# A change to a kernel

A Trainium2 kernel in raw Bass. Each change is traced through the code before it is run; then its result is given, and at the end why.

## The kernel

This version passes the check below. Lines that stand in the diff are not repeated here, as marked.

~~~python
import concourse.bass as bass
from concourse import mybir
from contextlib import ExitStack
def dlrm_tower(nc, dense_ctx, ids, tables, W_top1, b_top1, W_top2, b_top2, W_top3, y_out):
    f32, f32r, i32 = mybir.dt.float32, mybir.dt.float32r, mybir.dt.int32
    ALU = mybir.AluOpType
    ACT = mybir.ActivationFunctionType
    P = 128
    B, F = ids.shape
    D = tables[0].shape[1]
    CTX = dense_ctx.shape[1]
    H1, H2 = W_top2.shape
# ... lines 13 to 34 stand in the diff
        return divmod(f, CI)
    def quad_features(q):
# ... lines 37 to 75 stand in the diff
        ident_zeroed = sem("ident_zeroed")
        ident_ready = sem("ident_ready")
        pads_ready = sem("pads_ready")
        rows_landed = [sem(f"rows_landed{i}") for i in range(RING)]
        w_landed = [sem(f"w_landed{i}") for i in range(STAGE // PER_DMA)]
        pairs_zeroed = sem("pairs_zeroed")
        pairs_loaded = sem("pairs_loaded")
        w_hi_ready = sem("w_hi_ready")
        w_lo_ready = sem("w_lo_ready")
        small_loaded = sem("small_loaded")
        transposed = sem("transposed")
        e_hi_ready = sem("e_hi_ready")
        e_lo_ready = sem("e_lo_ready")
        gram_done = sem("gram_done")
# ... lines 90 to 96 stand in the diff
        x_lo_ready = sem("x_lo_ready")
        wp_hi_ready = sem("wp_hi_ready")
        wp_lo_ready = sem("wp_lo_ready")
        h1_done = sem("h1_done")
        h1_ready = sem("h1_ready")
        h1_transposed = sem("h1_transposed")
# ... lines 103 to 128 stand in the diff
                yield w_pairs[ROWS * q + f + 1:ROWS * q + F, c, :], W_top1[pair_row(f):pair_row(f) + F - 1 - f, :]
            for q in range(4):
                f = 0
                while f < min(CI * (q + 1), F) - 1:
                    g0, g1 = max(CI * q, f + 1), min(CI * (q + 1), F)
                    c = place(g0)[1]
                    at = pair_row(f) + g0 - f - 1
                    if f + 1 < g0 and f + 2 < CI * q + 1:
                        step = pair_row(f + 1) - pair_row(f) - 1
                        src = W_top1[at:at + 2 * step, :].rearrange("(a c) n -> a c n", a=2)[:, 0:g1 - g0, :]
                        yield w_pairs[ROWS * q + f:ROWS * q + f + 2, c:c + g1 - g0, :], src
                        f += 2
                    else:
                        src = W_top1[at:at + g1 - g0, :].rearrange("(a c) n -> a c n", a=1)
                        yield w_pairs[ROWS * q + f:ROWS * q + f + 1, c:c + g1 - g0, :], src
                        f += 1
            yield w_pairs[CTX_AT:CTX_AT + CTX, CI - 1, :], W_top1[CTX0:CTX0 + CTX, :]
# ... lines 146 to 191 stand in the diff
            nc.gpsimd.memset(ident[:, :], 0.0).then_inc(ident_zeroed, 1)
            pool.wait_ge(ident_zeroed, 1)
            nc.gpsimd.affine_select(out=ident[:, :], in_=ident[:, :], compare_op=ALU.not_equal, fill=1.0,
                                    base=0, pattern=[[-1, P]], channel_multiplier=1).then_inc(ident_ready, 1)
            for k in range(NT * NQ):
                t, q = divmod(k, NQ)
                if k == 0:
                    pool.wait_ge(ids0_loaded, 16)
                if k == NQ:
                    pool.wait_ge(ids_loaded, 16)
                for f in quad_features(q):
                    n = t * F + f
                    if n >= RING:
                        old_t, old_f = divmod(n - RING, F)
                        pool.wait_ge(transposed, old_t * NQ + old_f // QF + 1)
                    nc.gpsimd.indirect_dma_start(
                        rows[:, n % RING, :], None, tables[f],
                        bass.IndirectOffsetOnAxis(ids_sb[:, t, f:f + 1], 0)).then_inc(rows_landed[n % RING], 16)
        @block.scalar
# ... lines 211 to 232 stand in the diff
                                                tp_ps[k % 2][0:CTX, QF - 1, :], ACT.Copy)
                last.then_inc(e_hi_ready, 1)
            def half_a(t, part):
                act.wait_ge(gram_done, GP * t + part + 1)
# ... lines 237 to 345 stand in the diff
                                                   x_hi[CTX_AT:CTX_AT + CTX, CI - 1, :], ALU.subtract)
# ... lines 347 to 370 stand in the diff
                    dve.wait_ge(wp_hi_ready, c + 1)
                    nc.vector.tensor_tensor(wp[:, 1, c, :], w_pairs[:, c, :], wp[:, 0, c, :],
                                            ALU.subtract).then_inc(wp_lo_ready, 1)
# ... lines 374 to 466 stand in the diff
                    last = nc.tensor.transpose(tp_ps[k % 2][0:CTX, QF - 1, :], ctx_sb[:, t, :], ident[:, :])
                last.then_inc(transposed, 1)
            def embeddings_h1(t, q, first=0, end=QF):
                if q == 0 and first == 0 and t >= 2:
                    pe.wait_ge(h1_ready, 2 * (t - 1))
                pe.wait_ge(e_lo_ready, t * NQ + q + 1)
# ... lines 473 to 479 stand in the diff
                    if f == quad_features(q)[-1]:
                        last.then_inc(e_used, 1)
            def gram(t, part):
# ... lines 483 to 505 stand in the diff
                    out = h1_ps[t % 2][:, :]
# ... lines 507 to 606 stand in the diff
    import numpy as _np
    import concourse.bacc as _bacc
    from concourse import mybir as _mybir
    from concourse.bass_utils import run_bass_kernel_spmd as _run
    nc = _bacc.Bacc("TRN2", target_bir_lowering=False, num_devices=1, dynamic_dma_scratch_size=2048)
    arrays, aps = {}, {}
    for name in _INS:
        a = _np.ascontiguousarray(inputs[name])
        arrays[f"in_{name}"] = a
        aps[name] = nc.dram_tensor(f"in_{name}", a.shape, _mybir.dt.from_np(a.dtype), kind="ExternalInput").ap()
    y = nc.dram_tensor("out_y", (aps["ids"].shape[0], 1), _mybir.dt.from_np(_np.dtype("float32")),
                       kind="ExternalOutput").ap()
    dlrm_tower(nc, aps["dense_ctx"], aps["ids"], [aps[n] for n in _TABLES], aps["W_top1"], aps["b_top1"],
               aps["W_top2"], aps["b_top2"], aps["W_top3"], y)
    return _run(nc, [arrays], core_ids=[0]).results[0]["out_y"]
~~~

## The check

Each version is built for the chip and then run in the instruction-level simulator with its race detector on. The run must end, and the outputs must be finite and agree with the reference within bounds. A version can fail by a data race, a semaphore race, a deadlock, NaN or inf, wrong values, a read of memory that it has not written, or a refusal by the build. The simulator fills memory that was never written with NaN and refuses most reads of bytes that still belong to an earlier tile.

## Change 1, to the kernel above

~~~diff
--- before.py
+++ after.py
@@ -13,22 +13,26 @@
     NT = B // P
     QF = 4
     NQ = -(-F // QF)
-    RING = 14
+    RING = 16
     SPG = 4
     ROWS = P // SPG
-    FM = F + F % 2
     NG = P // SPG
     GP = 8
     PG = NG // GP
+    FM = F + F % 2
+    GM = SPG * FM
     GSTEP = 256
     CI = -(-(F + 1) // 4)
     CTX_AT = 3 * ROWS
-    STAGE = 10
     PER_DMA = 2
+    STAGE_A, STAGE_Y = 8, 6
+    STAGE = STAGE_A + STAGE_Y
     PAIR0 = F * D
     CTX0 = PAIR0 + F * (F - 1) // 2
     HC = H1 // P
-    assert B == NT * P and D == P and CTX < ROWS and H1 == 512 and P + H2 <= H1 and F == 4 * CI - 1 and F <= ROWS
+    MC = H2 // P
+    assert B == NT * P and D == P and CTX < ROWS and H1 == 512 and H2 == 256 and F == 4 * CI - 1 and F <= ROWS
+    assert STAGE_Y * H1 <= NG * GM
     def pair_row(f):
         return PAIR0 + f * (F - 1) - f * (f - 1) // 2
     def place(f):
@@ -37,39 +41,47 @@
         return range(QF * q, min(QF * q + QF, F))
     ctx = ExitStack()
     with ctx:
-        def sb(name, shape, dt):
-            return ctx.enter_context(nc.sbuf_tensor(name, shape, dt))
+        sizes = [("w_hi", F * H1), ("w_lo", F * H1), ("e", 2 * P * ROWS), ("wp", 2 * CI * H1), ("x", 2 * CI * P),
+                 ("y", NG * GM), ("stage_a", STAGE_A * H1), ("w2", HC * H2), ("rows", RING * D), ("h1T", H1),
+                 ("h2T", MC * P), ("y_row", P), ("ident", P), ("ids_sb", NT * F), ("ctx_sb", NT * CTX), ("b2", 8),
+                 ("w3", 8)]
+        home, end = {}, -(-nc.sbuf_base // 32) * 32
+        for name, n in sizes:
+            home[name] = end
+            end += -(-4 * n // 32) * 32
+        def sb(name, shape, dt, at=None):
+            return nc.alloc_sbuf_tensor_at(name, shape, dt, offset=home[name] if at is None else at)
         def sem(name):
             return ctx.enter_context(nc.semaphore(name))
         w_hi = sb("w_hi", [P, F, H1], f32r)
         w_lo = sb("w_lo", [P, F, H1], f32r)
-        w_pairs = sb("w_pairs", [P, CI, H1], f32)
-        e = sb("e", [P, 2, 2, P, ROWS], f32r)
-        wp = e[:, 0, :, :, :].rearrange("p h b f -> p h (b f)")[:, :, 0:CI * H1].rearrange(
-            "p h (c n) -> p h c n", n=H1)
-        x_hi = sb("x_hi", [P, CI, P], f32r)
-        x_lo = sb("x_lo", [P, CI, P], f32r)
+        e = sb("e", [P, 2, P, ROWS], f32r)
+        wp = sb("wp", [P, 2, CI, H1], f32r)
+        w_pairs = sb("w_pairs", [P, CI, H1], f32, at=home["wp"] + 4 * CI * H1)
+        x = sb("x", [P, 2, CI, P], f32r)
+        x_hi, x_lo = x[:, 0, :, :], x[:, 1, :, :]
+        x_full = sb("x_full", [P, CI, P], f32, at=home["x"] + 4 * CI * P)
+        y = sb("y", [P, NG * GM], f32)
+        y_groups = y[:, :].rearrange("p (g m) -> p g m", m=GM)
+        h1 = y[:, 0:H1]
+        stage_a = sb("stage_a", [P, STAGE_A, H1], f32)
+        stage_y = y[:, 0:STAGE_Y * H1].rearrange("p (s n) -> p s n", n=H1)
+        h1T = sb("h1T", [P, HC, P], f32)
+        h2T = sb("h2T", [P, MC, P], f32)
+        w2 = sb("w2", [P, HC, H2], f32)
         rows = sb("rows", [P, RING, D], f32)
-        stage = sb("stage", [P, STAGE, H1], f32)
-        h1 = stage[:, 0, :]
-        h1T = stage[:, 0, :].rearrange("p (c b) -> p c b", c=HC)
-        w2 = stage[:, 1:3, :].rearrange("p a (c n) -> p (a c) n", n=H2)
-        y = stage[:, 3:10, :].rearrange("p a n -> p (a n)").rearrange("p (g m) -> p g m", m=SPG * FM)
-        x_first = stage[:, 0:2, :].rearrange("p a n -> p (a n)")[:, 0:CI * P].rearrange("p (c b) -> p c b", c=CI)
-        x_later = w_pairs[:, :, 0:P]
+        ident = sb("ident", [P, P], f32)
         ids_sb = sb("ids_sb", [P, NT, F], i32)
         ctx_sb = sb("ctx_sb", [P, NT, CTX], f32)
-        b2 = w_pairs[:, 0, P:P + H2]
-        w3 = w_pairs[:, 1, P:P + H2]
-        h2 = w_pairs[:, 2, P:P + H2]
-        products = w_pairs[:, 3, P:P + H2]
-        y_col = w_pairs[:, 4, P:P + 1]
-        ident = sb("ident", [P, P], f32)
+        y_row = sb("y_row", [P, P], f32)
+        b2 = sb("b2", [P, MC], f32)
+        w3 = sb("w3", [P, MC], f32)
         h1_ps = [ctx.enter_context(nc.psum_tensor(f"h1_ps{i}", [P, H1], f32)) for i in range(2)]
         tp_ps = [ctx.enter_context(nc.psum_tensor(f"tp_ps{i}", [P, QF, P], f32)) for i in range(2)]
         gram_ps = ctx.enter_context(nc.psum_tensor("gram_ps", [P, 4 * 512], f32))
-        h1T_ps = gram_ps[:, 0:1024].rearrange("p (h n) -> p h n", h=2)[:, :, 0:HC // 2 * P]
-        h2_ps = gram_ps[:, 1024:1024 + H2]
+        h1T_ps = [gram_ps[:, 512 * i:512 * i + HC // 2 * P] for i in range(2)]
+        h2T_ps = [gram_ps[:, 512 * m:512 * m + P] for m in range(MC)]
+        y_ps = gram_ps[0:1, 512 * MC:512 * MC + P]
         ids0_loaded = sem("ids0_loaded")
         ids_loaded = sem("ids_loaded")
         ctx_loaded = sem("ctx_loaded")
@@ -90,7 +102,6 @@
         e_used = sem("e_used")
         half_a_ready = sem("half_a_ready")
         y_sum_ready = sem("y_sum_ready")
-        x_zeroed = sem("x_zeroed")
         x_act_moved = sem("x_act_moved")
         x_dve_moved = sem("x_dve_moved")
         x_hi_ready = sem("x_hi_ready")
@@ -103,26 +114,30 @@
         h1T_dve_ready = sem("h1T_dve_ready")
         h1T_act_ready = sem("h1T_act_ready")
         h2_done = sem("h2_done")
-        h2_ready = sem("h2_ready")
+        h2_act_ready = sem("h2_act_ready")
+        h2_dve_ready = sem("h2_dve_ready")
+        y_done = sem("y_done")
         y_ready = sem("y_ready")
         y_stored = sem("y_stored")
-        def tile_e(part, t, f0, f1):
-            return e[:, min(t, 1), part, :, f0:f1].rearrange("p b f -> p f b")
+        def features(part, f0, f1):
+            return e[:, part, :, f0:f1].rearrange("p b f -> p f b")
+        def stage(c, n=1):
+            s = c % STAGE
+            return stage_a[:, s:s + n, :] if s < STAGE_A else stage_y[:, s - STAGE_A:s - STAGE_A + n, :]
         def w_sem(c):
             return w_landed[c % STAGE // PER_DMA]
         def w_count(c):
             return 16 * (c // STAGE + 1)
         def gram_view(part, b):
             banks = gram_ps[:, part % 2 * PG * GSTEP:(part % 2 + 1) * PG * GSTEP]
-            return banks.rearrange("p (g m) -> p g m", m=GSTEP)[:, :, b * SPG * FM:(b + 1) * SPG * FM]
-        def moves(t, half, s):
-            x = x_first if t == 0 else x_later
+            return banks.rearrange("p (g m) -> p g m", m=GSTEP)[:, :, b * GM:(b + 1) * GM]
+        def moves(half, s):
             gs = slice(half * NG // 2, (half + 1) * NG // 2)
             for q in range(4):
                 n = min(CI, F - CI * q)
-                to = x[ROWS * q:ROWS * q + F, 0:n, :].rearrange("p c (g s) -> p c g s", s=SPG)
+                to = x_full[ROWS * q:ROWS * q + F, 0:n, :].rearrange("p c (g s) -> p c g s", s=SPG)
                 at = s * FM + CI * q
-                yield to[:, :, gs, s], y[ROWS * s:ROWS * s + F, gs, at:at + n].rearrange("p g c -> p c g")
+                yield to[:, :, gs, s], y_groups[ROWS * s:ROWS * s + F, gs, at:at + n].rearrange("p g c -> p c g")
         def pair_weight_loads():
             for f in range(F - 1):
                 q, c = place(f)
@@ -146,46 +161,37 @@
             yield w_pairs[CTX_AT + CTX:CTX_AT + CTX + 1, CI - 1, :], b_top1.rearrange("(a n) -> a n", a=1)
         X_RUNS = [(P, 0, 3), (P, 3, CI - 1), (CTX_AT, CI - 1, CI)]
         NR = len(X_RUNS)
-        def run_of(t, x, run):
+        def run_of(part, run):
             partitions, c0, c1 = run
-            x = x if x is not None else x_first if t == 0 else x_later
-            return x[0:partitions, c0:c1, :]
+            return part[0:partitions, c0:c1, :]
         N_PAIR_LOADS = len(list(pair_weight_loads()))
         block = ctx.enter_context(nc.Block())
         @block.sync
         def _(sp):
             ids_v = ids.rearrange("(t p) f -> p t f", p=P)
             sp.dma_start(ids_sb[:, 0, :], ids_v[:, 0, :]).then_inc(ids0_loaded, 16)
-            pair_loads = list(pair_weight_loads())
-            n_pair_loads = len(pair_loads)
             for c in range(0, F, PER_DMA):
                 n = min(PER_DMA, F - c)
                 if c >= STAGE:
                     sp.wait_ge(w_lo_ready, c + n - STAGE)
-                elif c >= 4:
-                    sp.wait_ge(rows_landed[c - 4], 16)
-                sp.dma_start(stage[:, c % STAGE:c % STAGE + n, :],
+                if c >= 6:
+                    sp.wait_ge(rows_landed[(c - 6) % RING], 16 * ((c - 6) // RING + 1))
+                sp.dma_start(stage(c, n),
                              W_top1[c * D:(c + n) * D, :].rearrange("(c p) n -> p c n", p=P)).then_inc(w_sem(c), 16)
                 if c == 0:
                     sp.dma_start(ids_sb[:, 1:NT, :], ids_v[:, 1:NT, :]).then_inc(ids_loaded, 16)
                     sp.dma_start(ctx_sb[:, :, :], dense_ctx.rearrange("(t p) f -> p t f", p=P)).then_inc(ctx_loaded, 16)
-                if c >= STAGE - PER_DMA:
-                    if c == STAGE - PER_DMA:
-                        sp.wait_ge(pairs_zeroed, 1)
-                    for _ in range(3):
-                        dst, src = pair_loads.pop(0)
-                        sp.dma_start(dst, src).then_inc(pairs_loaded, 16)
-            for dst, src in pair_loads:
+            sp.wait_ge(pairs_zeroed, 1)
+            for dst, src in pair_weight_loads():
                 sp.dma_start(dst, src).then_inc(pairs_loaded, 16)
-            assert n_pair_loads == N_PAIR_LOADS
-            sp.wait_ge(x_lo_ready, NR)
-            sp.dma_start(w2, W_top2.rearrange("(c p) n -> p c n", p=P)).then_inc(small_loaded, 16)
-            sp.wait_ge(wp_lo_ready, CI)
-            sp.dma_start(b2, b_top2.rearrange("(a n) -> a n", a=1).broadcast_to([P, H2])).then_inc(small_loaded, 16)
-            sp.dma_start(w3, W_top3.rearrange("n o -> o n").broadcast_to([P, H2])).then_inc(small_loaded, 16)
+            sp.dma_start(w2[:, :, :], W_top2.rearrange("(c p) n -> p c n", p=P)).then_inc(small_loaded, 16)
+            sp.dma_start(b2[:, :], b_top2.rearrange("(m p) -> p m", p=P),
+                         allow_slow_non_contiguous=True).then_inc(small_loaded, 16)
+            sp.dma_start(w3[:, :], W_top3.rearrange("(m p) o -> p (m o)", p=P),
+                         allow_slow_non_contiguous=True).then_inc(small_loaded, 16)
             for t in range(NT):
                 sp.wait_ge(y_ready, t + 1)
-                sp.dma_start(y_out[t * P:(t + 1) * P, :], y_col).then_inc(y_stored, 16)
+                sp.dma_start(y_out[t * P:(t + 1) * P, :].rearrange("p o -> o p"), y_row[0:1, :]).then_inc(y_stored, 16)
             sp.wait_ge(y_stored, 16 * NT)
         @block.gpsimd
         def _(pool):
@@ -211,22 +217,18 @@
         def _(act):
             def split_w(c):
                 act.wait_ge(w_sem(c), w_count(c))
-                nc.scalar.activation(w_hi[:, c, :], stage[:, c % STAGE, :], ACT.Copy).then_inc(w_hi_ready, 1)
+                nc.scalar.activation(w_hi[:, c, :], stage(c)[:, 0, :], ACT.Copy).then_inc(w_hi_ready, 1)
             def split_e(t, q):
                 k = t * NQ + q
                 fs = quad_features(q)
-                if t == 0:
-                    for c in fs:
-                        split_w(c)
-                if t >= 2:
-                    act.wait_ge(e_used, k - NQ + 1)
-                    if q == 0:
-                        act.wait_ge(gram_done, GP * t)
+                if q == 0 and t >= 1:
+                    act.wait_ge(e_used, NQ * t)
+                    act.wait_ge(gram_done, GP * t)
                 act.wait_ge(transposed, k + 1)
-                last = nc.scalar.activation(tile_e(0, t, fs[0], fs[-1] + 1), tp_ps[k % 2][:, 0:len(fs), :], ACT.Copy)
+                last = nc.scalar.activation(features(0, fs[0], fs[-1] + 1), tp_ps[k % 2][:, 0:len(fs), :], ACT.Copy)
                 if q == NQ - 1:
                     if t == 0:
-                        act.wait_ge(pads_ready, 7)
+                        act.wait_ge(pads_ready, 3)
                     else:
                         act.wait_ge(h1_done, t)
                     last = nc.scalar.activation(x_hi[CTX_AT:CTX_AT + CTX, CI - 1, :],
@@ -237,109 +239,94 @@
                 if part == 0 and t == 0:
                     act.wait_ge(w_lo_ready, F)
                 if part == 0 and t >= 1:
-                    act.wait_ge(x_dve_moved, t)
-                nc.scalar.activation(y[:, part * PG:(part + 1) * PG, :], gram_view(part, 0), ACT.Copy,
+                    act.wait_ge(h1_transposed, 2 * t)
+                nc.scalar.activation(y_groups[:, part * PG:(part + 1) * PG, :], gram_view(part, 0), ACT.Copy,
                                      scale=0.5).then_inc(half_a_ready, 1)
             def move_x(t, half, s):
                 act.wait_ge(y_sum_ready, GP * t + GP // 2 * (half + 1))
                 if t == 0:
-                    act.wait_ge(x_zeroed, 1)
-                if t == 1:
-                    act.wait_ge(wp_lo_ready, CI)
-                if t >= 2:
-                    act.wait_ge(x_lo_ready, NR * t)
-                for dst, src in moves(t, half, s):
+                    act.wait_ge(pads_ready, 3)
+                if t >= 1:
+                    act.wait_ge(h1_done, t)
+                for dst, src in moves(half, s):
                     last = nc.scalar.activation(dst, src, ACT.Copy)
                 if half == 1 and s == 1:
                     last.then_inc(x_act_moved, 1)
             def split_x(t):
                 act.wait_ge(x_act_moved, t + 1)
                 act.wait_ge(x_dve_moved, t + 1)
-                if t >= 1:
-                    act.wait_ge(h1_done, t)
                 for run in X_RUNS:
-                    nc.scalar.activation(run_of(t, x_hi, run), run_of(t, None, run), ACT.Copy).then_inc(x_hi_ready, 1)
+                    nc.scalar.activation(run_of(x_hi, run), run_of(x_full, run), ACT.Copy).then_inc(x_hi_ready, 1)
             def split_wp():
-                act.wait_ge(gram_done, GP)
-                act.wait_ge(e_used, NQ)
                 act.wait_ge(pairs_loaded, 16 * N_PAIR_LOADS)
                 for c in range(CI):
                     nc.scalar.activation(wp[:, 0, c, :], w_pairs[:, c, :], ACT.Copy).then_inc(wp_hi_ready, 1)
             def relu_h1(t):
                 act.wait_ge(h1_done, t + 1)
-                if t == 0:
-                    act.wait_ge(w_lo_ready, F)
-                else:
-                    act.wait_ge(h2_done, t)
                 for half in range(2):
                     cols = slice(half * H1 // 2, (half + 1) * H1 // 2)
                     nc.scalar.activation(h1[:, cols], h1_ps[t % 2][:, cols], ACT.Relu).then_inc(h1_ready, 1)
             def copy_h1T(t):
                 act.wait_ge(h1_transposed, 2 * t + 2)
-                nc.scalar.activation(h1T[:, HC // 2:HC, :].rearrange("p c b -> p (c b)"), h1T_ps[:, 1, :],
+                nc.scalar.activation(h1T[:, HC // 2:HC, :].rearrange("p c b -> p (c b)"), h1T_ps[1],
                                      ACT.Copy).then_inc(h1T_act_ready, 1)
+            def relu_h2(t):
+                act.wait_ge(h2_done, MC * t + 1)
+                nc.scalar.activation(h2T[:, 0, :], h2T_ps[0], ACT.Relu, bias=b2[:, 0:1]).then_inc(h2_act_ready, 1)
             def sums(t, first, end):
                 for part in range(first, end):
                     half_a(t, part)
             for q in range(NQ):
+                for c in quad_features(q):
+                    split_w(c)
                 split_e(0, q)
-            sums(0, 0, 2)
-            split_e(1, 0)
-            sums(0, 2, 5)
-            split_e(1, 1)
-            move_x(0, 0, 0)
-            sums(0, 5, 6)
-            split_e(1, 2)
-            move_x(0, 0, 1)
-            sums(0, 6, 8)
-            split_e(1, 3)
-            move_x(0, 1, 0)
-            move_x(0, 1, 1)
-            split_x(0)
-            split_wp()
-            split_e(1, 4)
-            relu_h1(0)
-            split_e(1, 5)
-            copy_h1T(0)
-            split_e(1, 6)
             for t in range(1, NT):
-                sums(t, 0, 5)
-                move_x(t, 0, 0)
-                sums(t, 5, 6)
-                move_x(t, 0, 1)
-                sums(t, 6, 7)
-                if t + 1 < NT:
-                    split_e(t + 1, 0)
-                sums(t, 7, 8)
-                move_x(t, 1, 0)
-                move_x(t, 1, 1)
-                split_x(t)
-                if t + 1 < NT:
-                    split_e(t + 1, 1)
-                    split_e(t + 1, 2)
-                    relu_h1(t)
-                    split_e(t + 1, 3)
-                    copy_h1T(t)
-                    split_e(t + 1, 4)
-                    split_e(t + 1, 5)
-                    split_e(t + 1, 6)
-            relu_h1(NT - 1)
-            copy_h1T(NT - 1)
+                u = t - 1
+                sums(u, 0, GP)
+                split_e(t, 0)
+                if u >= 1:
+                    relu_h2(u - 1)
+                split_e(t, 1)
+                move_x(u, 0, 0)
+                move_x(u, 0, 1)
+                split_e(t, 2)
+                move_x(u, 1, 0)
+                move_x(u, 1, 1)
+                split_x(u)
+                split_e(t, 3)
+                if t == 1:
+                    split_wp()
+                split_e(t, 4)
+                relu_h1(u)
+                split_e(t, 5)
+                copy_h1T(u)
+                if t == NT - 1:
+                    relu_h2(u)
+                split_e(t, 6)
+            u = NT - 1
+            sums(u, 0, 5)
+            move_x(u, 0, 0)
+            sums(u, 5, 6)
+            move_x(u, 0, 1)
+            sums(u, 6, 8)
+            move_x(u, 1, 0)
+            move_x(u, 1, 1)
+            split_x(u)
+            relu_h1(u)
+            copy_h1T(u)
+            relu_h2(u)
         @block.vector
         def _(dve):
             def split_w(c):
                 dve.wait_ge(w_hi_ready, c + 1)
-                nc.vector.tensor_tensor(w_lo[:, c, :], stage[:, c % STAGE, :], w_hi[:, c, :],
+                nc.vector.tensor_tensor(w_lo[:, c, :], stage(c)[:, 0, :], w_hi[:, c, :],
                                         ALU.subtract).then_inc(w_lo_ready, 1)
             def split_e(t, q):
                 k = t * NQ + q
                 fs = quad_features(q)
-                if t == 0 and q >= 1:
-                    for c in fs:
-                        split_w(c)
                 dve.wait_ge(e_hi_ready, k + 1)
-                last = nc.vector.tensor_tensor(tile_e(1, t, fs[0], fs[-1] + 1), tp_ps[k % 2][:, 0:len(fs), :],
-                                               tile_e(0, t, fs[0], fs[-1] + 1), ALU.subtract)
+                last = nc.vector.tensor_tensor(features(1, fs[0], fs[-1] + 1), tp_ps[k % 2][:, 0:len(fs), :],
+                                               features(0, fs[0], fs[-1] + 1), ALU.subtract)
                 if q == NQ - 1:
                     last = nc.vector.tensor_tensor(x_lo[CTX_AT:CTX_AT + CTX, CI - 1, :],
                                                    tp_ps[k % 2][0:CTX, QF - 1, :],
@@ -347,24 +334,20 @@
                 last.then_inc(e_lo_ready, 1)
             def add_b(t, part):
                 dve.wait_ge(half_a_ready, GP * t + part + 1)
-                sums = y[:, part * PG:(part + 1) * PG, :]
+                sums = y_groups[:, part * PG:(part + 1) * PG, :]
                 nc.vector.tensor_tensor(sums, sums, gram_view(part, 1), ALU.add).then_inc(y_sum_ready, 1)
             def move_x(t, half, s):
                 dve.wait_ge(y_sum_ready, GP * t + GP // 2 * (half + 1))
-                if t == 0:
-                    dve.wait_ge(x_zeroed, 1)
-                if t == 1:
-                    dve.wait_ge(wp_lo_ready, CI)
-                if t >= 2:
-                    dve.wait_ge(x_lo_ready, NR * t)
-                for dst, src in moves(t, half, s):
+                if t >= 1:
+                    dve.wait_ge(h1_done, t)
+                for dst, src in moves(half, s):
                     last = nc.vector.tensor_copy(dst, src)
                 if half == 1 and s == 3:
                     last.then_inc(x_dve_moved, 1)
             def split_x(t):
                 for i, run in enumerate(X_RUNS):
                     dve.wait_ge(x_hi_ready, NR * t + i + 1)
-                    nc.vector.tensor_tensor(run_of(t, x_lo, run), run_of(t, None, run), run_of(t, x_hi, run),
+                    nc.vector.tensor_tensor(run_of(x_lo, run), run_of(x_full, run), run_of(x_hi, run).bitcast(f32),
                                             ALU.subtract).then_inc(x_lo_ready, 1)
             def split_wp():
                 for c in range(CI):
@@ -374,93 +357,77 @@
             def copy_h1T(t):
                 dve.wait_ge(h1_transposed, 2 * t + 1)
                 nc.vector.tensor_copy(h1T[:, 0:HC // 2, :].rearrange("p c b -> p (c b)"),
-                                      h1T_ps[:, 0, :]).then_inc(h1T_dve_ready, 1)
-            def finish_y(t):
-                dve.wait_ge(h2_done, t + 1)
-                if t == 0:
-                    dve.wait_ge(small_loaded, 48)
-                nc.vector.tensor_tensor(h2, h2_ps, b2, ALU.add).then_inc(h2_ready, 1)
-                dve.wait_ge(h2_ready, t + 1)
+                                      h1T_ps[0]).then_inc(h1T_dve_ready, 1)
+            def relu_h2(t):
+                dve.wait_ge(h2_done, MC * t + 2)
+                nc.vector.tensor_scalar(h2T[:, 1, :], h2T_ps[1], b2[:, 1:2], 0.0, ALU.add,
+                                        ALU.max).then_inc(h2_dve_ready, 1)
+            def copy_y(t):
+                dve.wait_ge(y_done, t + 1)
                 if t >= 1:
                     dve.wait_ge(y_stored, 16 * t)
-                nc.vector.scalar_tensor_tensor(products, h2, 0.0, w3, ALU.max, ALU.mult,
-                                               accum_out=y_col).then_inc(y_ready, 1)
+                nc.vector.tensor_copy(y_row[0:1, :], y_ps).then_inc(y_ready, 1)
             def sums(t, first, end):
                 for part in range(first, end):
                     add_b(t, part)
-            def zero_unused():
-                for i in range(2):
-                    for part in range(2):
-                        nc.vector.memset(e[:, i, part, :, F:ROWS].bitcast(f32), 0.0).then_inc(pads_ready, 1)
-                for x in (x_hi, x_lo):
-                    nc.vector.memset(x[:, :, :].bitcast(f32), 0.0).then_inc(pads_ready, 1)
-                dve.wait_ge(pads_ready, 6)
-                nc.vector.memset(x_hi[CTX_AT:P, CI - 1, :].bitcast(f32), 1.0).then_inc(pads_ready, 1)
             nc.vector.memset(w_pairs[:, :, :], 0.0).then_inc(pairs_zeroed, 1)
-            for c in quad_features(0):
-                split_w(c)
-            zero_unused()
+            nc.vector.memset(x[:, :, :, :].bitcast(f32), 0.0).then_inc(pads_ready, 1)
+            nc.vector.memset(e[:, :, :, F:ROWS].bitcast(f32), 0.0).then_inc(pads_ready, 1)
+            dve.wait_ge(pads_ready, 2)
+            nc.vector.memset(x_hi[CTX_AT:P, CI - 1, :].bitcast(f32), 1.0).then_inc(pads_ready, 1)
             for q in range(NQ):
+                for c in quad_features(q):
+                    split_w(c)
                 split_e(0, q)
-            dve.wait_ge(w_lo_ready, F)
-            nc.vector.memset(x_first, 0.0).then_inc(x_zeroed, 1)
-            sums(0, 0, 2)
-            split_e(1, 0)
-            sums(0, 2, 5)
-            split_e(1, 1)
-            move_x(0, 0, 2)
-            sums(0, 5, 6)
-            split_e(1, 2)
-            move_x(0, 0, 3)
-            sums(0, 6, 8)
-            split_e(1, 3)
-            move_x(0, 1, 2)
-            move_x(0, 1, 3)
-            split_x(0)
-            split_wp()
-            split_e(1, 4)
-            split_e(1, 5)
-            copy_h1T(0)
-            split_e(1, 6)
             for t in range(1, NT):
+                u = t - 1
+                sums(u, 0, GP)
+                split_e(t, 0)
+                if u >= 1:
+                    relu_h2(u - 1)
+                split_e(t, 1)
+                if u >= 1:
+                    copy_y(u - 1)
+                move_x(u, 0, 2)
+                move_x(u, 0, 3)
+                split_e(t, 2)
+                move_x(u, 1, 2)
+                move_x(u, 1, 3)
+                split_x(u)
+                split_e(t, 3)
                 if t == 1:
-                    finish_y(0)
-                sums(t, 0, 5)
-                move_x(t, 0, 2)
-                sums(t, 5, 6)
-                move_x(t, 0, 3)
-                sums(t, 6, 7)
-                if t + 1 < NT:
-                    split_e(t + 1, 0)
-                sums(t, 7, 8)
-                move_x(t, 1, 2)
-                move_x(t, 1, 3)
-                split_x(t)
-                if t + 1 < NT:
-                    split_e(t + 1, 1)
-                    split_e(t + 1, 2)
-                    split_e(t + 1, 3)
-                    copy_h1T(t)
-                    split_e(t + 1, 4)
-                    finish_y(t)
-                    split_e(t + 1, 5)
-                    split_e(t + 1, 6)
-            copy_h1T(NT - 1)
-            finish_y(NT - 1)
+                    split_wp()
+                split_e(t, 4)
+                split_e(t, 5)
+                copy_h1T(u)
+                if t == NT - 1:
+                    relu_h2(u)
+                    copy_y(u)
+                split_e(t, 6)
+            u = NT - 1
+            sums(u, 0, 5)
+            move_x(u, 0, 2)
+            sums(u, 5, 6)
+            move_x(u, 0, 3)
+            sums(u, 6, 8)
+            move_x(u, 1, 2)
+            move_x(u, 1, 3)
+            split_x(u)
+            copy_h1T(u)
+            relu_h2(u)
+            copy_y(u)
         @block.tensor
         def _(pe):
-            def transposes(t, q, first=0, end=QF):
+            def transposes(t, q):
                 k = t * NQ + q
                 if k == 0:
                     pe.wait_ge(ident_ready, 1)
-                if k >= 2 and first == 0:
+                if k >= 2:
                     pe.wait_ge(e_lo_ready, k - 1)
-                for i, f in list(enumerate(quad_features(q)))[first:end]:
+                for i, f in enumerate(quad_features(q)):
                     n = t * F + f
                     pe.wait_ge(rows_landed[n % RING], 16 * (n // RING + 1))
                     last = nc.tensor.transpose(tp_ps[k % 2][:, i, :], rows[:, n % RING, :], ident[:, :])
-                if end < QF:
-                    return
                 if q == NQ - 1:
                     if t == 0:
                         pe.wait_ge(ctx_loaded, 16)
@@ -473,7 +440,7 @@
                 for f in quad_features(q)[first:end]:
                     if t == 0:
                         pe.wait_ge(w_lo_ready, f + 1)
-                    out, hi, lo = h1_ps[t % 2][:, :], tile_e(0, t, f, f + 1)[:, 0, :], tile_e(1, t, f, f + 1)[:, 0, :]
+                    out, hi, lo = h1_ps[t % 2][:, :], features(0, f, f + 1)[:, 0, :], features(1, f, f + 1)[:, 0, :]
                     nc.tensor.matmul(out, hi, w_hi[:, f, :], start=f == 0, stop=False)
                     nc.tensor.matmul(out, hi, w_lo[:, f, :], start=False, stop=False)
                     last = nc.tensor.matmul(out, lo, w_hi[:, f, :], start=False, stop=False)
@@ -483,23 +450,28 @@
                 if part == 0:
                     pe.wait_ge(e_lo_ready, (t + 1) * NQ)
                     if t == 0:
-                        pe.wait_ge(pads_ready, 7)
-                if part == 1 and t >= 1:
-                    pe.wait_ge(h2_ready, t)
+                        pe.wait_ge(pads_ready, 3)
+                    if t >= 1:
+                        pe.wait_ge(h1T_dve_ready, t)
+                        pe.wait_ge(h1T_act_ready, t)
+                    if t == NT - 1:
+                        pe.wait_ge(y_ready, t)
+                    elif t >= 2:
+                        pe.wait_ge(y_ready, t - 1)
                 if part >= 2:
                     pe.wait_ge(y_sum_ready, GP * t + part - 1)
                 for g in range(PG):
                     b = SPG * (part * PG + g)
                     at = (part % 2 * PG + g) * GSTEP
-                    pair = e[:, min(t, 1), :, b:b + SPG, :]
-                    last = nc.tensor.matmul(gram_ps[:, at:at + 2 * SPG * FM],
+                    pair = e[:, :, b:b + SPG, :]
+                    last = nc.tensor.matmul(gram_ps[:, at:at + 2 * GM],
                                             pair[:, 0, :, :].rearrange("p s f -> p (s f)"),
                                             pair[:, :, :, 0:FM], start=True, stop=True)
                 last.then_inc(gram_done, 1)
-            def pairs_h1(t):
-                for c in range(CI):
-                    for i, (_, first, _) in enumerate(X_RUNS):
-                        if c == first:
+            def pairs_h1(t, first=0, end=CI):
+                for c in range(first, end):
+                    for i, (_, start, _) in enumerate(X_RUNS):
+                        if c == start:
                             pe.wait_ge(x_lo_ready, NR * t + i + 1)
                     if t == 0:
                         pe.wait_ge(wp_lo_ready, c + 1)
@@ -507,100 +479,93 @@
                     nc.tensor.matmul(out, x_hi[:, c, :], wp[:, 0, c, :], start=False, stop=False)
                     nc.tensor.matmul(out, x_hi[:, c, :], wp[:, 1, c, :], start=False, stop=False)
                     last = nc.tensor.matmul(out, x_lo[:, c, :], wp[:, 0, c, :], start=False, stop=c == CI - 1)
-                last.then_inc(h1_done, 1)
+                if end == CI:
+                    last.then_inc(h1_done, 1)
             def transpose_h1(t):
                 for half in range(2):
                     pe.wait_ge(h1_ready, 2 * t + half + 1)
                     for i in range(HC // 2):
                         c = half * HC // 2 + i
-                        last = nc.tensor.transpose(h1T_ps[:, half, i * P:(i + 1) * P], h1[:, c * P:(c + 1) * P],
+                        last = nc.tensor.transpose(h1T_ps[half][:, i * P:(i + 1) * P], h1[:, c * P:(c + 1) * P],
                                                    ident[:, :])
                     last.then_inc(h1_transposed, 1)
             def layer2(t):
                 if t == 0:
                     pe.wait_ge(small_loaded, 48)
-                for c in range(HC):
-                    if c == 0:
-                        pe.wait_ge(h1T_dve_ready, t + 1)
-                    if c == HC // 2:
-                        pe.wait_ge(h1T_act_ready, t + 1)
-                    last = nc.tensor.matmul(h2_ps, h1T[:, c, :], w2[:, c, :], start=c == 0, stop=c == HC - 1)
-                last.then_inc(h2_done, 1)
-            def grams(t, f):
+                for m in range(MC):
+                    for c in range(HC):
+                        if m == 0 and c == 0:
+                            pe.wait_ge(h1T_dve_ready, t + 1)
+                        if m == 0 and c == HC // 2:
+                            pe.wait_ge(h1T_act_ready, t + 1)
+                        if t + 2 < NT and c == 0:
+                            pe.wait_ge(y_sum_ready, GP * (t + 2) - 1)
+                        last = nc.tensor.matmul(h2T_ps[m], w2[:, c, m * P:(m + 1) * P], h1T[:, c, :],
+                                                start=c == 0, stop=c == HC - 1)
+                    last.then_inc(h2_done, 1)
+            def layer3(t):
+                if t + 2 < NT:
+                    pe.wait_ge(y_sum_ready, GP * (t + 2))
+                pe.wait_ge(h2_act_ready, t + 1)
+                nc.tensor.matmul(y_ps, w3[:, 0:1], h2T[:, 0, :], start=True, stop=False)
+                pe.wait_ge(h2_dve_ready, t + 1)
+                nc.tensor.matmul(y_ps, w3[:, 1:2], h2T[:, 1, :], start=False, stop=True).then_inc(y_done, 1)
+            def grams(t):
                 gram(t, 0)
-                for part in range(1, GP):
-                    embeddings_h1(t, f // QF, f % QF, f % QF + 1)
-                    f += 1
-                    if part == 6 and t + 1 < NT:
-                        transposes(t + 1, 0)
-                    gram(t, part)
-                for f in range(f, F):
-                    embeddings_h1(t, f // QF, f % QF, f % QF + 1)
+                gram(t, 1)
+                embeddings_h1(t, 6, 0, 1)
+                gram(t, 2)
+                embeddings_h1(t, 6, 1, 2)
+                gram(t, 3)
+                embeddings_h1(t, 6, 2)
+                gram(t, 4)
                 if t + 1 < NT:
-                    transposes(t + 1, 1)
-                    embeddings_h1(t + 1, 0)
-                    transposes(t + 1, 2)
+                    transposes(t + 1, 0)
+                gram(t, 5)
+                gram(t, 6)
+                gram(t, 7)
             transposes(0, 0)
-            for q in range(NQ - 1):
-                if q < 3:
-                    transposes(0, q + 1)
-                    embeddings_h1(0, q)
+            for q in range(1, NQ):
+                transposes(0, q)
+                embeddings_h1(0, q - 1)
+            for t in range(1, NT):
+                u = t - 1
+                grams(u)
+                if u >= 1:
+                    layer2(u - 1)
+                transposes(t, 1)
+                embeddings_h1(t, 0)
+                if u >= 1:
+                    layer3(u - 1)
+                transposes(t, 2)
+                embeddings_h1(t, 1)
+                transposes(t, 3)
+                embeddings_h1(t, 2)
+                if t >= 2:
+                    pairs_h1(u, 0, 3)
+                transposes(t, 4)
+                embeddings_h1(t, 3)
+                if t == 1:
+                    pairs_h1(u, 0, 3)
                 else:
-                    transposes(0, q + 1, 0, 2)
-                    embeddings_h1(0, q, 0, 1)
-                    transposes(0, q + 1, 2, 3)
-                    embeddings_h1(0, q, 1, 2)
-                    transposes(0, q + 1, 3)
-                    embeddings_h1(0, q, 2)
-            gram(0, 0)
-            gram(0, 1)
-            embeddings_h1(0, 6, 0, 1)
-            transposes(1, 0)
-            gram(0, 2)
-            embeddings_h1(0, 6, 1, 2)
-            gram(0, 3)
-            embeddings_h1(0, 6, 2)
-            gram(0, 4)
-            transposes(1, 1)
-            embeddings_h1(1, 0, 0, 2)
-            gram(0, 5)
-            embeddings_h1(1, 0, 2)
-            gram(0, 6)
-            transposes(1, 2)
-            embeddings_h1(1, 1, 0, 2)
-            gram(0, 7)
-            embeddings_h1(1, 1, 2)
-            embeddings_h1(1, 2, 0, 1)
-            transposes(1, 3)
-            embeddings_h1(1, 2, 1)
-            embeddings_h1(1, 3, 0, 3)
-            transposes(1, 4)
-            embeddings_h1(1, 3, 3)
-            pairs_h1(0)
-            transposes(1, 5)
-            embeddings_h1(1, 4, 0, 1)
-            transpose_h1(0)
-            transposes(1, 6)
-            embeddings_h1(1, 4, 1, 2)
-            layer2(0)
-            grams(1, 18)
-            for t in range(2, NT):
-                pairs_h1(t - 1)
-                embeddings_h1(t, 1, 0, 2)
-                transposes(t, 3)
-                transpose_h1(t - 1)
-                embeddings_h1(t, 1, 2)
-                transposes(t, 4)
-                layer2(t - 1)
+                    pairs_h1(u, 3)
                 transposes(t, 5)
-                embeddings_h1(t, 2, 0, 2)
+                if t == 1:
+                    pairs_h1(u, 3)
+                embeddings_h1(t, 4)
+                transpose_h1(u)
+                if t == NT - 1:
+                    layer2(u)
                 transposes(t, 6)
-                embeddings_h1(t, 2, 2)
-                embeddings_h1(t, 3, 0, QF if t + 1 < NT else 1)
-                grams(t, 16 if t + 1 < NT else 13)
-            pairs_h1(NT - 1)
-            transpose_h1(NT - 1)
-            layer2(NT - 1)
+                embeddings_h1(t, 5)
+                if t == NT - 1:
+                    layer3(u)
+            u = NT - 1
+            grams(u)
+            pairs_h1(u)
+            transpose_h1(u)
+            layer2(u)
+            layer3(u)
 _TABLES = [f"tbl_{f}" for f in range(27)]
 _INS = ["dense_ctx", "ids"] + _TABLES + ["W_top1", "b_top1", "W_top2", "b_top2", "W_top3"]
 def kernel(**inputs):
~~~

### Trace

1. Hunks in order.
- Constants: RING 16, GM = 112, STAGE = 8+6 = 14, MC = 2. F = 27, NQ = 7, CI = 7, CTX_AT = 96, NG = 32, PG = 4.
- SBUF placed by hand with `alloc_sbuf_tensor_at`. One `e`. `w_pairs` (f32) lies over `wp[:, 1]`, `x_full` (f32) over `x_lo`. `y` holds `y_groups`, `h1`, `stage_y`. PSUM: `h1T_ps[0..1]` and `h2T_ps[0..1]` in `gram_ps` banks 0 and 1, `y_ps` in bank 2.
- Semaphores: `x_zeroed`, `h2_ready` removed; `h2_act_ready`, `h2_dve_ready`, `y_done` added.
- Helpers `features`, `stage`, `moves`, `run_of`.
- SP: new stage waits, pair loads afterwards, `w2`/`b2`/`w3` loaded without waits, `y_row` stored.
- ACT, DVE: new waits, `relu_h2`, `copy_y`, three pad memsets, new order.
- PE: `gram` waits, split `pairs_h1`, transposed `layer2`, new `layer3`, new order.

2. Space, in words per partition: 13824·2 + 8192 + 7168 + 1792 + 3584 + 4096 + 1024 + 2048 + 512 + 256 + 128 + 128 = 56576, or 226304 bytes. `b2` and `w3` add 64, giving 226368. The Trainium skill page "SBUF — State Buffer" gives 224 KiB = 229376 active. With the 2048 scratch, 960 bytes remain for `ids_sb`, `ctx_sb` and any further base. Each tile costs 108 + 4·CTX bytes, at most 232 since CTX < 32. B and CTX are not printed. NT = 4 needs at most 448 + 512 = 960 with padding and fits if there is no further base; larger NT with large CTX would not. The total cannot be closed.

3. Stage ring. `stage(c, 2)` for even s never crosses s = 8; assert 3072 ≤ 3584 holds. c = 14 waits `w_lo_ready` ≥ 2, c = 26 (n = 1) ≥ 13, slot 12, `w_sem` index 6, count 32. The throttle at c = 6 waits `rows_landed[0]` ≥ 16, at c = 22 `rows_landed[0]` ≥ 32 (n = 16). Can n = 16+16 land early and pass the value? n = 32 needs `transposed` ≥ 5, which follows `e_lo_ready` ≥ 3 only. Feature 22 load versus n = 32: transposes(0,4) needs split_e(0,2), weights 0..11 only. So `rows_landed[0]` can reach 48 with SP unordered against it. At c = 6: n = 16 needs only `transposed` ≥ 1, so the increment to 32 is unordered with SP's wait for 16. However n = 16 is issued after PE's wait saw 16, so the value 16 is always reached by DMA n = 0 alone. The wait is met by one determined increment. Deadlock? c = 20 waits n = 14, c = 26 waits n = 20 (needs `transposed` ≥ 2): no dependence on later weights.

4. Aliases under two names. `w_pairs` is memset, loaded after `pairs_zeroed`, read by ACT after `pairs_loaded`. DVE `tensor_tensor(wp[:, 1, c, :], w_pairs[:, c, :], wp[:, 0, c, :])` writes the same bytes under `wp` after `wp_hi_ready` ≥ c+1; chunk c of `w_pairs` is never read again, and PE reads under `wp`. Sound.

5. `x_full` is a different tensor over `x_lo`'s bytes. The zeroing is `memset(x[:, :, :, :].bitcast(f32), 0.0)`, under the name `x`; the `memset(x_first, 0.0)` is removed. `moves` writes `x_full[32q:32q+27, 0:n, :]`, n = 7, 7, 7, 6 for q = 0..3. `split_x` reads `run_of(x_full, run)` for (128, 0, 3), (128, 3, 6), (96, 6, 7): all 128 partitions. Partitions 27..31, 59..63, 91..95, 123..127 are never written under `x_full`; their last writer is the memset under `x`. The simulator refuses most reads of bytes that still belong to an earlier tile. ACT's first `activation(run_of(x_hi, run), run_of(x_full, run), ACT.Copy)` at t = 0 reads such bytes, with certainty once reached. Physically they hold zero, so the values would be right; the fault is one of ownership. On later tiles the same rows were last written under `x` by the DVE subtract.

6. Single `e`. split_e(t,0) waits `e_used` ≥ 7t and `gram_done` ≥ 8t. PE issues embeddings(u,6,2) (range 24..26, index 2 is f = 26, increments) and gram 7 without needing split_e(t,0). transposes(t,0) waits `e_lo_ready` ≥ 7t−1, already met. DVE's lo write follows `e_hi_ready`. Pads: three increments, waits for 3. The race closes on those two waits.

7. `y` reuse. half_a(0,0) waits `w_lo_ready` ≥ 27, so `stage_y` is free. relu_h1(u) waits `h1_done` ≥ u+1, which follows `x_lo_ready` and both move semaphores. half_a(t,0) waits `h1_transposed` ≥ 2t; PE issues transpose_h1(u) before grams(t). All are views of one tensor.

8. `gram_ps` banks. Even parts use banks 0–1, odd 2–3. transpose_h1(u) follows `h1_ready`, hence all sums of u. gram(t,0) waits both h1T copies. layer2(u−1) after grams(u) waits `y_sum_ready` ≥ 8(u+1)−1, covering part 6; t+2 < NT holds as u−1 ≤ NT−3. Its m = 1 matmul writes bank 1 while ACT reads bank 0. layer3(u−1) waits 8(u+1), covering part 7 in bank 2. transpose_h1(u) over h2T_ps of u−1: layer3 earlier on PE waited both relus. layer2(NT−2) directly after transpose_h1: m = 0, c = 0 waits `h1T_dve_ready` (bank 0 read), ACT's bank 1 read is waited at c = 2, before m = 1. gram(t,0) waits `y_ready` ≥ t−1, or t on the last tile. No bank conflict found.

9. `h1T`, `h2T`, `b2`. copy_h1T(u) follows `h1_transposed`, issued after layer2(u−1) on PE; "PSUM — Partial Sum Buffer" states matmuls complete in program order. relu_h2(u) follows `h2_done`, later than layer3(u−1). `b2`, `w3` are covered through `small_loaded` ≥ 48 in layer2(0). `copy_y` waits `y_stored`.

10. `x` columns at CTX_AT, c = 6. split_e(t,6) waits `h1_done` ≥ t; PE issues pairs_h1(u,3) before transposes(t,6). Moves wait `h1_done` ≥ t, and `x_lo` context rows are outside run 3. Deadlock test in the loop: PE pairs_h1(u,0,3) needs split_x(u), placed after split_e(t,2) on both engines; transposes(t,3) precede it. At t = 1 `wp_lo_ready` comes after split_e(1,3), needing transposes(1,3), issued. Last trip: layer2(u), relu_h2, layer3 needs `e_lo_ready` for q = 5 (done), then copy_y, then DVE split_e(t,6). No cycle.

11. Operands: `tensor_scalar` with a pointer and an immediate, ReLU with a bias pointer, one-column stationary `w3` into one partition are legal; DVE's two SBUF inputs start at partition 0.

12. Weighing. The space sum of step 2 is possible as a build refusal but unproven. Steps 3 and 6–10 close. Step 5 is met on every schedule: the first ACT split_x reads `x_full` gap partitions written only under `x`. The forecast is a refused read of another tensor's bytes.

Verdict before the run: it reads memory that it has not written, or goes out of bounds (chance of passing: 35 in 100).

### Result

The version read memory that it had not written, or went out of bounds.

~~~text
RuntimeError: Attempt to read data for sbuf tensor x_full_55 (id: 12) accessed memory that's potentially conflicting with
  - x_54 (line 53, 
~~~

## Trying a fix

Step 5 found this. The message is cut after `line 53,`: `x_full_55` is the reading tensor, `x_54` the conflicting one. Gap rows can have no read under `x_full` or get one shared owner; quadrant runs supply the former on every tile. `w_pairs` needs no such change.

~~~diff
--- before.py
+++ after.py
@@ -160,9 +160,9 @@
             yield w_pairs[CTX_AT:CTX_AT + CTX, CI - 1, :], W_top1[CTX0:CTX0 + CTX, :]
             yield w_pairs[CTX_AT + CTX:CTX_AT + CTX + 1, CI - 1, :], b_top1.rearrange("(a n) -> a n", a=1)
-        X_RUNS = [(P, 0, 3), (P, 3, CI - 1), (CTX_AT, CI - 1, CI)]
+        X_RUNS = [(q, 0, min(CI, F - CI * q)) for q in range(4)]
         NR = len(X_RUNS)
         def run_of(part, run):
-            partitions, c0, c1 = run
-            return part[0:partitions, c0:c1, :]
+            q, c0, c1 = run
+            return part[ROWS * q:ROWS * q + F, c0:c1, :]
         N_PAIR_LOADS = len(list(pair_weight_loads()))
         block = ctx.enter_context(nc.Block())
~~~

Each run now reads exactly the 27 rows and 7, 7, 7 or 6 chunks that `moves` writes; gap rows keep zeros written under `x`, where the matmuls read them. `NR` becomes 4, and every producer and wait takes its count from `X_RUNS`; all four starts are 0, so PE waits for all before chunk 0. No space is added. A later fault, hidden because the run stopped early, is the main risk, so passing is likely but not sure. Chance of passing: 76 in 100.

The patched version passed the check.

The run confirms that no read under `x_full` meets bytes owned by `x`; the patched version was not run on a chip. The patch cures the fault by narrowing the reads, and it orders more than before: PE's chunk 0 now waits for four runs, not the first of three. "gap rows keep zeros" is false for `x_hi`, chunk 6, partitions 123..127, where the memset writes 1.0; past the context rows `x_lo` is zero there.

## Why change 1 failed

The rule comes from the check and the message: most reads are refused where the bytes still belong to another tensor. Before the change, `x_first` and `x_later` were views of `stage` and `w_pairs`, written and read under one tensor. `memset(x_first, 0.0)` with `x_zeroed` cleared the first tile's gaps. At this read only the checker objects: by the code the gap bytes hold zeros, written before the read (not run on a chip).

The trace in hindsight. Step 5 decided it, with the real cause. Its words "all 128 partitions" are false for the third run: `(CTX_AT, CI - 1, CI)` reads 96 partitions. The first two runs read 128, so the finding stands.

The sums of step 2 recount correctly (56576 words, 226368 bytes, 960 left). That step rested on the unprinted B, CTX and base. The kernel built, which settles that space doubt and shows that the build accepts the operand forms of step 11.

Step 3 closed c = 6 and left c = 22 to the same argument: n = 32 is issued only after PE's wait saw 32 in `rows_landed[0]`, so its increment comes after those that SP's wait counts. The patched version ran to the end, through `relu_h2` and `layer3`, with no race or deadlock reported, which agrees with steps 3 and 6–10.

To carry over. When a change places a second tensor over the bytes of another with `alloc_sbuf_tensor_at`, compare the partitions and columns last written under the new name with those read under it. A memset issued under the other name does not cover the gaps for the simulator.
